# A change to a kernel

A Trainium2 kernel in raw Bass. Each change is traced through the code before it is run; then its result is given, and at the end why.

## The inputs

The reference program's inputs, by name, type and shape:

~~~text
x: float32 [12500, 256]
src: int32 [200000]
dst: int32 [200000]
L0_gnn_W: float32 [256, 512]
L0_gnn_b: float32 [256]
L0_ffn_router_w: float32 [8, 256]
L0_ffn_w1: float32 [8, 256, 256]
L0_ffn_b1: float32 [8, 256]
L0_ffn_w2: float32 [8, 256, 256]
L0_ffn_b2: float32 [8, 256]
~~~

## The kernel

This version passes the check below. Parts that the changes do not touch are left out, as marked.

~~~python
import concourse.bass as bass
from concourse import mybir
from concourse.alu_op_type import AluOpType as ALU
from contextlib import ExitStack
P = 128
N = 12500
D = 256
E = 8
EDGES = 200000
T = (N + P - 1) // P
TAIL = N - (T - 1) * P
NP = T * P
CH = 125
NCH = EDGES // CH
GC = 32
# ... lines 16 to 22 stand in the diff
PA = ND + 1
KP, KR = 100, 4
H1, H2 = 4, 25
TP = H1 * H2
assert TP >= T
KEY = 16384
B = 7
NB = T // B
G = E * (E - 1) // 2
NT = (N + G * (P - 1)) // P
# ... lines 33 to 38 left out
BLK = 9
PAIRS = T // 2
# ... lines 41 to 43 left out
ROUTED = [(n, min(RG, T - n)) for n in range(0, T, RG)]
PIECES = [(n, B) for n in range(0, T - B, B)] + [(91, 4), (95, 3)]
TURNED = [(n, t, min(2, first + more - t)) for n, (first, more) in enumerate(PIECES) for t in range(first, first + more, 2)]
# ... lines 47 to 53 left out
class Count:
    def __init__(self, eng, sem):
        self.eng, self.sem, self.base, self.n = eng, sem, 0, 0
    def start(self, base):
        self.base, self.n = base, 0
    def done(self, instruction):
        instruction.then_inc(self.sem, 1)
        self.n += 1
    def settle(self):
        self.eng.wait_ge(self.sem, self.base + self.n)
def gnn_moe(nc, x, src_cols, edge_rows, wg, bg, rw, w1, b1, w2, b2, out):
    f32, f16, bf16, i32, u16, u8 = (mybir.dt.float32, mybir.dt.float16, mybir.dt.bfloat16, mybir.dt.int32, mybir.dt.uint16,
                               mybir.dt.uint8)
    ACT = mybir.ActivationFunctionType
    AX = mybir.AxisListType
    ds = bass.ds
# ... lines 70 to 74 left out
    with ctx:
        def sb(name, shape, dt):
            return ctx.enter_context(nc.sbuf_tensor(name, shape, dt))
        def sem(name):
            return ctx.enter_context(nc.semaphore(name))
        big = sb("big", [P, T * D * 4], u8)
# ... lines 81 to 90 left out
        rstd = sb("rstd", [P, T], f32)
        nmr = sb("nmr", [P, T], f32)
# ... lines 93 to 100 left out
        mvb = sb("mvb", [P, 2, 2, 2], f32)
        stdb = sb("stdb", [P, 2, 2], f32)
        sumb = sb("sumb", [P, 2, 2], f32)
        negm = sb("negm", [P, 2, 2], f32)
# ... lines 105 to 116 left out
        pow2 = sb("pow2", [P, NG], i32)
# ... lines 118 to 123 left out
        class Arena:
            def __init__(self, base, size):
                self.at, self.base, self.size = 0, base, size
            def take(self, shape, dt):
                n = SIZE[dt]
                for s in shape[1:]:
                    n *= s
                a = self.base[0:shape[0], self.at:self.at + n].bitcast(dt)
                self.at += (n + 31) // 32 * 32
                assert self.at <= self.size, self.at
                names = "abcdef"[:len(shape) - 1]
                if len(names) > 1:
                    a = a.rearrange(f"p ({' '.join(names)}) -> p {' '.join(names)}",
                                    **{k: s for k, s in zip(names, shape[1:])})
                return a
        xs = Arena(big, T * D * 4).take([P, T, D], f32)
        one = Arena(arena, arena_bytes)
        lo7 = one.take([CH, NCH], bf16)
        hi1 = one.take([CH, NCH], bf16)
        hi2 = one.take([CH, NCH], bf16)
        prep = Arena(arena, arena_bytes)
        prep.at = one.at
        srcs = prep.take([CH, NCH], i32)
        part = prep.take([CH, NCH], i32)
        oh_lo = one.take([CH, GC, P, 2], bf16)
        oh_hi = one.take([CH, GC, TP, 2], bf16)
# ... lines 150 to 156 stand in the diff
        xl = one.take([P, 2, 2 * D], f16)
        pb = one.take([P, 2, 2 * D], f32)
        wst = one.take([P, 2, 2 * D], f32)
        wgf = wst.rearrange("p k d -> p (k d)")
        onesh = one.take([P, P], f16)
# ... lines 162 to 167 stand in the diff
        found = two.take([P, B, CH], f32)
        wm = two.take([P, B], f32)
        wmi = two.take([P, B], i32)
        wabs = two.take([P, B], f32)
        pg = two.take([P, 2, B, D], f32)
        tT = two.take([P, 2, 2 * D], f32)
        b2t = two.take([P, E, D], f32)
        three = Arena(big, T * D * 4)
# ... lines 176 to 187 left out
        base = three.take([64, T], bf16)
# ... lines 189 to 205 left out
        four = Arena(arena, arena_bytes)
# ... lines 207 to 213 left out
        bank = [ctx.enter_context(nc.psum_tensor(f"bank{i}", [P, 512], f32)) for i in range(8)]
        s_src, s_small, s_wg = sem("s_src"), sem("s_small"), sem("s_wg")
        wgs_ready, s_edges, keys_ready, s_keys = sem("wgs_ready"), sem("s_edges"), sem("keys_ready"), sem("s_keys")
        s_x = [sem(f"s_x{i}") for i in range(NB // 2)]
        s_wst = [sem("s_wst0"), sem("s_wst1")]
        w_prep = sem("w_prep")
        zeroed, iota_ready, consts_ready = sem("zeroed"), sem("iota_ready"), sem("consts_ready")
# ... lines 221 to 228 stand in the diff
        brow_zeroed, bparts_ready, s_brows = sem("brow_zeroed"), sem("bparts_ready"), sem("s_brows")
        agg_stored = [sem("agg_stored0"), sem("agg_stored1")]
        s_brow = sem("s_brow")
        cid_ready, scaled = sem("cid_ready"), sem("scaled")
        er_full = [sem("er_full0"), sem("er_full1")]
# ... lines 234 to 256 left out
        x_chunk = T // len(s_x)
# ... lines 258 to 265 left out
        def wait_tile(eng, semaphore, i, u, more):
# ... lines 267 to 289 left out
        def word(eng, k):
            return eng.value_load(tab[0:1, ds(k, 1)])
# ... lines 292 to 299 left out
        def _(sp):
            def load_x(c):
                n = x_chunk if c < len(s_x) - 1 else x_chunk - 1
                sp.dma_start(xs[:, c * x_chunk:c * x_chunk + n, :], tokens(x, c * x_chunk, n)).then_inc(s_x[c], 16)
            sp.dma_start(srcs, src_cols).then_inc(s_src, 16)
            sp.wait_ge(s_src, 16)
            sp.dma_start(bgs[:, :], bg.rearrange("(a d) -> a d", a=1).broadcast_to([P, D])).then_inc(s_small, 16)
            load_x(0)
            sp.dma_start(wgf, wg).then_inc(s_wg, 16)
            sp.dma_start(rws[:, :, :].rearrange("p a e -> p (a e)"), rw).then_inc(s_small, 16)
            sp.dma_start(b1s[:, :, :].rearrange("p a e -> p (a e)"), b1).then_inc(s_small, 16)
            for q in range(4):
                sp.dma_start(keys[q], key_part(edge_rows, q)).then_inc(s_edges, 16)
            load_x(1)
            sp.wait_ge(s_small, 48)
            sp.dma_start(agg_rows[NP:NP + P, :], bgs[:, :]).then_inc(s_brow, 16)
            sp.wait_ge(brow_zeroed, 1)
# ... lines 317 to 326 stand in the diff
            def store_agg(i, k):
                sp.wait_ge(agg_copied, i + 1)
                sp.dma_start(agg_rows[ds(2 * i * P, 2 * P), :].rearrange("(k p) d -> p k d", p=P),
                             pb[:, k, :].rearrange("p (k d) -> p k d", k=2)).then_inc(agg_stored[k], 16)
            def store_and_load(i, k, w, e):
                store_agg(i, k)
                sp.wait_ge(w_prep, i - IB)
                load_weight(w, e, k)
            sp.wait_ge(keys_ready, 1)
            for q in range(4):
                sp.dma_start(key_part(key_rows, q), keys[q]).then_inc(s_keys, 16)
            sp.wait_ge(wgs_ready, 1)
            for k in range(2):
                load_weight(w1, k, k)
            with sp.Fori(0, (IB - 1) // 2) as j:
                for k in range(2):
                    store_agg(2 * j + k, k)
            for i in range(IB - 1, IB + 1):
# ... lines 345 to 350 stand in the diff
            sp.wait_ge(w_prep, 2 * E)
            sp.wait_ge(cid_ready, 1)
            sp.wait_ge(agg_stored[0], 16 * (T // 4 + 1))
            sp.wait_ge(agg_stored[1], 16 * (T // 4))
            sp.dma_start(b2t.rearrange("p e d -> p (e d)"),
                         b2.rearrange("(a e) d -> a (e d)", a=1).broadcast_to([P, E * D])).then_inc(s_b2, 16)
            for n, (first, more) in enumerate(PIECES):
                sp.wait_ge(t_ready, first + more)
                sp.dma_start(tok_rows[first * P:(first + more) * P, 0:D].rearrange("(s p) d -> p s d", p=P),
                             t32[:, n % 2, 0:more, :]).then_inc(rows_stored[n % 2], 16)
            sp.wait_ge(meta_ready, 1)
            sp.dma_start(tok_rows[:, D:ROW].rearrange("(t p) m -> p t m", p=P), meta[:, :, :]).then_inc(meta_stored, 16)
            for k in range(DEPTH):
                sp.wait_ge(out_stored[k], 16 * len(range(k, NT, DEPTH)))
        @block.gpsimd
        def _(pool):
            did = Count(pool, pool_done)
            gp = nc.gpsimd
            gp.iota(iota, [[1, P], [0, 2]], 0, 0, allow_small_or_imprecise_dtypes=True).then_inc(iota_ready, 1)
            gp.memset(brow, 0.0).then_inc(brow_zeroed, 1)
            for j in range(GC):
# ... lines 372 to 379 stand in the diff
            did.done(gp.memset(identh[:, :], 0.0))
# ... lines 381 to 387 stand in the diff
            gp.iota(kcode, [[KEY, CH]], KEY, 0, allow_small_or_imprecise_dtypes=True).then_inc(consts3_ready, 1)
            did.done(gp.memset(tri, 1.0))
            gp.memset(ones, 1.0).then_inc(consts3_ready, 1)
            did.done(gp.memset(qr[:, :], 1.0))
            did.settle()
            gp.memset(qr[0:32, :], float(P)).then_inc(consts3_ready, 1)
            gp.iota(iota2[:, :, :], [[1, P], [0, 2]], 0, 0, allow_small_or_imprecise_dtypes=True).then_inc(consts3_ready, 1)
            gp.iota(tval[:, :], [[1, T]], 0, 0, allow_small_or_imprecise_dtypes=True).then_inc(consts3_ready, 1)
            did.done(gp.memset(identg[:, :, :], 0.0))
            gp.iota(jrow[:, :], [[1, NT]], 0, 0, allow_small_or_imprecise_dtypes=True).then_inc(consts3_ready, 1)
            gp.iota(pone[:, :], [[1, 1]], 1, 1, allow_small_or_imprecise_dtypes=True).then_inc(consts3_ready, 1)
            did.done(gp.memset(steps[:, 0:1], 0.0))
            did.done(gp.memset(steps[:, 1:2], 1.0))
            gp.iota(rank, [[-1, E]], E, 0, allow_small_or_imprecise_dtypes=True).then_inc(consts3_ready, 1)
            did.settle()
            gp.affine_select(out=tri, in_=tri, compare_op=ALU.is_gt, fill=0.0, base=0,
                             pattern=[[1, P]], channel_multiplier=-1).then_inc(consts3_ready, 1)
            for first in (0, 32):
                did.done(gp.affine_select(out=identg[:, :, :], in_=identg[:, :, :], compare_op=ALU.not_equal, fill=1.0,
                                          base=-first, pattern=[[-1, G], [0, 2]], channel_multiplier=1))
                did.settle()
            g = -1
            for a in range(E - 1):
                g += E - 1 - a
                change = float(a + 3 - E) if a < E - 2 else 0.0
# ... lines 413 to 429 left out
            for n, (first, more) in enumerate(PIECES):
                pool.wait_ge(gat_ready, (first + more - 1) // B + 1)
                if n >= 2:
                    pool.wait_ge(pg_used, n - 1)
                for s in range(more):
                    t = first + s
                    gp.indirect_dma_start(pg[:, n % 2, s, :], None, agg_rows,
                                          bass.IndirectOffsetOnAxis(gat[:, t:t + 1], 0)).then_inc(pg_full[n % 2], 16)
            def gather_tile(j):
                gp.indirect_dma_start(xg[:, j % DEPTH, :], None, tok_rows,
# ... lines 440 to 446 left out
            for j in range(NT):
                pool.wait_ge(o_ready, j + 1)
                gp.indirect_dma_start(out, bass.IndirectOffsetOnAxis(gidx[:, j:j + 1], 0), ob[:, j % DEPTH, :], None,
                                      bounds_check=N - 1, oob_is_err=False).then_inc(out_stored[j % DEPTH], 16)
                if j + DEPTH < NT:
                    gather_tile(j + DEPTH)
# ... lines 453 to 464 stand in the diff
            adid = Count(act, act_done)
            spare = meta[:, :, :].rearrange("p t m -> p (t m)").bitcast(bf16)
            junk = [spare[:, n * D:(n + 1) * D] for n in range(3)] + [mv[:, :, :].rearrange("p t m -> p (t m)").bitcast(bf16)[:, 0:D]]
            def row(t):
                return xs[:, ds(t, 1), :].rearrange("p a d -> p (a d)")
            def sums(p, k):
                for h in range(2):
                    last = sc.activation(junk[h], row(2 * p + h), ACT.Identity, accum_out=sumb[:, k, h:h + 1])
                return last
            def means(k):
                adid.done(sc.activation(negm[:, k, :], sumb[:, k, :], ACT.Copy, scale=-1.0 / D))
            def squares(p, k):
                for h in range(2):
                    last = sc.activation(junk[2 + h], row(2 * p + h), ACT.Square, bias=negm[:, k, h:h + 1],
                                         accum_out=sqb[:, k, h:h + 1])
                return last
            def root(k):
                sc.activation(stdb[:, k, :], sqb[:, k, :], ACT.Sqrt, bias=eps[:, :], scale=1.0 / D).then_inc(std_ready, 1)
            def deviation(p, k):
                act.wait_ge(var_ready, p - PA + 1)
                sc.activation(stdb[:, k, :], mvb[:, k, :, 1], ACT.Sqrt, bias=eps[:, :]).then_inc(std_ready, 1)
            def take_self(i, k):
# ... lines 487 to 493 stand in the diff
                                  bias=nmr[:, ds(t, 1)], scale=rstd[:, ds(t, 1)]).then_inc(xn_ready, 1)
            def take_high(i, k, first):
                act.wait_ge(xt_ready, i + 1)
                if not first:
                    act.wait_ge(g_ready, i - 1)
                sc.activation(xh[:, k, :], bank[k][:, :], ACT.Copy).then_inc(xh_ready, 1)
            def take_low(i, k, first):
# ... lines 501 to 503 left out
                sc.activation(xl[:, k, :], bank[7][:, :], ACT.Copy).then_inc(xl_ready, 1)
            def take_products(i, k, first):
# ... lines 506 to 508 left out
                sc.activation(pb[:, k, :], bank[5 + k][:, :], ACT.Copy, scale=1.0 / SCALE).then_inc(agg_copied, 1)
            def high_weight(m, k, ws, e):
                act.wait_ge(s_wst[k], 8 * (m - k) + 16)
                for c in range(2):
                    last = sc.activation(ws[0][c][:, ds(e, 1), :].rearrange("p e f -> p (e f)"),
                                         wst[:, k, c * D:(c + 1) * D], ACT.Copy, scale=SCALE)
                last.then_inc(w_high, 1)
# ... lines 516 to 542 stand in the diff
                    take_self(i, k)
                if not known or 0 <= i + 1 < T // 2:
                    take_low(i + 1, 1 - k, known and i + 1 < 2)
                if ws is not None:
                    high_weight(d - ND, 1 - k, ws, e)
            act.wait_ge(s_x[0], 16)
# ... lines 549 to 561 stand in the diff
            for c in range(1, 2 * PA // x_chunk + 1):
                act.wait_ge(s_x[c], 16)
            with act.Fori(2, ND // 2) as j:
                for k in range(2):
                    act_pair(2 * j + k, k)
            act_pair(ND - 1, (ND - 1) % 2)
            for m in range(E):
                act_pair(ND + m, (ND + m) % 2, groups=False, ws=w1s, e=m)
            act.wait_ge(s_keys, 64)
            for m in range(E, 2 * E):
                act_pair(ND + m, (ND + m) % 2, groups=False, ws=w2s, e=m - E)
            for d in range(ND + 2 * E, T // 2 + LAG):
                act_pair(d, d % 2, groups=False)
            def copy_transposed(m):
# ... lines 576 to 579 left out
                sc.activation(tT[:, m % 2, 0:n * D], bank[m % 2][:, 0:n * D], ACT.Copy).then_inc(ttc_ready, 1)
            m = 0
            for n, (first, more) in enumerate(PIECES):
                if n == 2:
                    act.wait_ge(s_b2, 16)
                    flat = b2t.rearrange("p e d -> p (e d)")
                    sc.activation(flat, flat, ACT.Copy, scale=SCALE).then_inc(b2_scaled, 1)
                act.wait_ge(var_ready, T // 2 - PA + n + 1)
                sc.activation(std[:, first:first + more], mv[:, first:first + more, 1], ACT.Sqrt,
                              bias=eps[:, :]).then_inc(std_ready, 1)
                act.wait_ge(ln_ready, T // 2 + n + 1)
                if n >= 2:
                    act.wait_ge(rows_stored[n % 2], 16 * (n // 2))
                for s in range(more):
                    t = first + s
                    sc.activation(t32[:, n % 2, s, :], xs[:, t, :], ACT.Identity, bias=nmr[:, t:t + 1],
                                  scale=rstd[:, t:t + 1]).then_inc(t_ready, 1)
# ... lines 597 to 604 left out
            sc.activation(e2v, m2, ACT.Exp).then_inc(lexp_ready, 1)
            for k in range(PAIRS // OB):
# ... lines 607 to 609 left out
                sc.activation(onval[:, k % 2, 0, :, :, :].rearrange("p t j q -> p (t j q)"),
                              onhi[:, k % 2, :, :, :].rearrange("p t j q -> p (t j q)"), ACT.Copy,
                              scale=pone[:, :]).then_inc(onval_ready, 1)
            act.wait_ge(tab_ready, 1)
            act.wait_ge(b2_scaled, 1)
            def high_tokens(i, u):
                wait_tile(act, xd_ready, i, u, 1)
                wait_tile(act, h_ready, i, u, -3)
                sc.activation(xth[:, u % 4, :], bank[u % 2][:, 0:2 * P], ACT.Copy).then_inc(xth_ready, 1)
            def high_hidden(i, u):
                wait_tile(act, gelu_ready, i, u, 1)
                wait_tile(act, y_ready, i, u, -3)
                sc.activation(hh[:, u % 4, :], h32[:, u % 2, :], ACT.Copy).then_inc(hh_ready, 1)
            def gelu(i, u, e):
                wait_tile(act, h_ready, i, u, 1)
                wait_tile(act, hl_ready, i, u, -1)
                for x in range(2):
                    for f in range(2):
                        at = (2 * x + f) * P
                        last = sc.activation(h32[:, u % 2, at:at + P], bank[2 + u % 2][:, at:at + P], ACT.Gelu,
                                             bias=b1s[:, ds(e[x], 1), f], scale=1.0 / SCALE)
                last.then_inc(gelu_ready, 1)
            def first_bias(i, u, e):
                if not isinstance(i, int) or i > 0:
                    act.wait_ge(out_stored[u], 16 * i)
                sc.activation(ob[:, u, :], b2t[:, ds(e[0], 1), :].rearrange("p a d -> p (a d)"), ACT.Identity,
                              bias=xg[:, u, D + 1:D + 2], scale=xg[:, u, D + 2:D + 3]).then_inc(bias_ready, 1)
# ... lines 637 to 642 left out
                    e = experts_of(known, u if j is None else j)
                    first_bias(i, u, e)
                    gelu(i, u, e)
            schedule(act, act_step)
        @block.tensor
        def _(pe):
            mm = nc.tensor.matmul
            pe.wait_ge(consts_ready, 7)
# ... lines 651 to 657 stand in the diff
                        last = mm(bank[4][:, h * TP:(h + 1) * TP], oh_lo[:, at, :, c % 2], oh_hi[:, at, :, c % 2],
                                  start=(c == 0), stop=(c == GC - 1))
                    last.then_inc(onehots_used, 1)
            def node_linear(i, k, first, early):
                pe.wait_ge(xl_ready, i + 1)
                if not first:
                    if early:
                        pe.wait_ge(self_taken, i - 1)
                    elif i >= IB + 2:
                        pe.wait_ge(self_added, i - IB - 1)
# ... lines 668 to 670 left out
                for h in range(2):
                    mm(bank[5 + k][:, h * D:(h + 1) * D], onesh, brow, start=True, stop=False)
                    if early:
                        mm(bank[2 + k][:, h * D:(h + 1) * D], idents[:, :],
                           xs[:, ds(2 * i + h, 1), :].rearrange("p a d -> p (a d)"), start=True, stop=False)
                    n = 0
                    for c in range(2):
                        for a, w in ((xh, 0), (xh, 1), (xl, 0)):
                            for to, half in ((bank[2 + k], 0), (bank[5 + k], 1)):
                                last = mm(to[:, h * D:(h + 1) * D], a[:, k, h * D + c * P:h * D + (c + 1) * P],
                                          wgs[:, w, c, half * D:(half + 1) * D],
                                          start=(not early and half == 0 and n == 0), stop=(n == 5))
                            n += 1
                last.then_inc(g_ready, 1)
            def node_transposes(i, k, first):
# ... lines 686 to 688 left out
                for h in range(2):
                    for c in range(2):
                        last = mm(bank[k][:, h * D + c * P:h * D + (c + 1) * P], xn[:, k, h, c * P:(c + 1) * P],
                                  ident[:, :], start=True, stop=True)
                last.then_inc(xt_ready, 1)
            def node_rest(i, k, first=False):
                if not first:
                    pe.wait_ge(xl_ready, i)
                for h in range(2):
                    for c in range(2):
                        mm(bank[7][:, h * D + c * P:h * D + (c + 1) * P], xn[:, k, h, c * P:(c + 1) * P],
                           ident[:, :], start=(h == 0 and c == 0), stop=False)
                pe.wait_ge(xh_ready, i + 1)
                mm(bank[7][:, :], nidenth[:, :], xh[:, k, :], start=False, stop=True).then_inc(rest_ready, 1)
            def pe_pair(d, k, groups=True):
                known = isinstance(d, int)
                i = d - LAG
                if groups:
                    groups_of_chunks(d)
                if not known or 0 <= i + 1 < T // 2:
                    node_transposes(i + 1, 1 - k, known and i + 1 < 2)
                if not known or i >= 0:
                    node_linear(i, k, known and i < 2, groups)
                if not known or 0 <= i + 1 < T // 2:
                    node_rest(i + 1, 1 - k, known and i + 1 < 1)
            pe_pair(0, 0)
            pe.wait_ge(s_brows, 48)
            for d in range(1, 4):
                pe_pair(d, d % 2)
            with pe.Fori(2, ND // 2) as j:
                for k in range(2):
                    pe_pair(2 * j + k, k)
            pe_pair(ND - 1, (ND - 1) % 2)
            for d in range(ND, T // 2 + LAG):
                pe_pair(d, d % 2, groups=False)
            pe.wait_ge(consts3_ready, 10)
            def logit(m):
                n, first, more = TURNED[m]
                pe.wait_ge(ttc_ready, m + 1)
                for h in range(more):
                    t = first + h
                    to = bank[LBANK[t // RG]][:, t % RG * E:(t % RG + 1) * E]
                    for c in range(2):
                        last = mm(to, tT[:, m % 2, h * D + c * P:h * D + (c + 1) * P], rws[:, c, :],
                                  start=(c == 0), stop=(c == 1))
                last.then_inc(lg_ready, 1)
            for m, (n, first, more) in enumerate(TURNED):
# ... lines 736 to 748 left out
            def count(n):
                pe.wait_ge(hot_ready, n + 1)
                first, more = ROUTED[n]
# ... lines 752 to 766 left out
            mm(bank[2][0:G, 100:101], tri[0:G, 0:G], ntb[:, 0:1], start=True, stop=True).then_inc(start_ready, 1)
# ... lines 768 to 809 left out
            def tile_hidden(i, u, parts):
                wait_tile(pe, xtl_ready, i, u, 1)
                wait_tile(pe, gelu_ready, i, u, -1)
                for x in range(2):
                    for f in range(2):
                        at = (2 * x + f) * P
# ... lines 816 to 822 left out
            def tile_out(i, u, parts):
                wait_tile(pe, hl_ready, i, u, 1)
                wait_tile(pe, o_ready, i, u, -1)
                for x in range(2):
                    to = bank[4 + u % 2][:, x * D:(x + 1) * D]
                    n = 0
                    for c in range(2):
                        for a, w in ((hh, 0), (hl, 0), (hh, 1)):
                            at = (2 * x + c) * P
# ... lines 832 to 843 left out
        def _(dve):
            ve = nc.vector
            did = Count(dve, vec_done)
            def step(instruction):
                did.done(instruction)
                did.settle()
# ... lines 850 to 856 left out
            did.done(ve.scalar_tensor_tensor(hi2, part, -float(H2), srcs, ALU.mult, ALU.add))
            def linear_weights():
                dve.wait_ge(s_small, 48)
                step(ve.tensor_scalar(brest, bgs[0:1, :], SCALE, None, ALU.mult))
                for n in range(3):
                    step(ve.tensor_copy(bpart[:, n, :], brest))
                    if n < 2:
                        step(ve.tensor_tensor(brest, brest, bpart[:, n, :], ALU.subtract))
                dve.sem_inc(bparts_ready, 1)
                dve.wait_ge(s_wg, 16)
                step(ve.tensor_scalar(wgf, wgf, SCALE, None, ALU.mult))
                step(ve.tensor_copy(wgs[:, 0, :, :].rearrange("p a b -> p (a b)"), wgf))
                ve.tensor_tensor(wgs[:, 1, :, :].rearrange("p a b -> p (a b)"), wgf,
                                 wgs[:, 0, :, :].rearrange("p a b -> p (a b)"), ALU.subtract).then_inc(wgs_ready, 1)
            def edge_keys():
                dve.wait_ge(s_edges, 64)
                dve.wait_ge(consts3_ready, 10)
                for q in range(4):
                    dst = keys[q].rearrange("p (r c) -> p r c", r=KR)[:, :, CH:2 * CH]
                    last = ve.tensor_tensor(dst, dst, kcode[0:KP, :].unsqueeze(1).broadcast_to([KP, KR, CH]), ALU.add)
                last.then_inc(keys_ready, 1)
            def statistics(p, k):
                for h in range(2):
                    last = ve.bn_stats(bst3[:, 2 * k + h, :], xs[:, ds(2 * p + h, 1), :].rearrange("p a d -> p (a d)"))
                did.done(last)
            def variance(k):
# ... lines 883 to 897 stand in the diff
                of = slice(h * GC // 2, (h + 1) * GC // 2)
# ... lines 899 to 919 stand in the diff
                ve.scalar_tensor_tensor(xp, bank[2 + k][:, :], 1.0 / SCALE, xp, ALU.mult, ALU.add
                                        ).then_inc(self_added, 1)
            def low_weight(m, k, ws, e):
                dve.wait_ge(w_high, m + 1)
                for c in range(2):
                    high, low = (ws[n][c][:, ds(e, 1), :].rearrange("p e f -> p (e f)") for n in range(2))
                    last = ve.scalar_tensor_tensor(low, wst[:, k, c * D:(c + 1) * D], SCALE, high, ALU.mult, ALU.subtract)
                last.then_inc(w_prep, 1)
# ... lines 928 to 958 stand in the diff
            per = 3
            for d in range(4):
                edge_step(d, d % 2, did.base + did.n)
            before = did.base + did.n - 4 * per
            with dve.Fori(2, ND // 2) as j:
# ... lines 964 to 972 stand in the diff
                    variance((d + 1) % 2)
                if d - LAG - 1 >= IB:
                    add_self(d - LAG - 1, (d - LAG - 1) % 2)
                m = d - ND - 1
# ... lines 977 to 997 stand in the diff
            for b in range(NB):
                of = slice(b * B, (b + 1) * B)
                dve.wait_ge(er_full[b % 2], 16 * B * (b // 2 + 1))
                for s in range(B):
                    t = b * B + s
                    last = ve.scalar_tensor_tensor(found[:, s, :], er[:, b % 2, s, 0:CH], nid[:, t:t + 1],
                                                   er[:, b % 2, s, CH:2 * CH], ALU.is_equal, ALU.mult)
                step(last)
                dve.sem_inc(er_used, 1)
                step(ve.tensor_reduce(wm, found, AX.X, ALU.max))
                ve.tensor_copy(wmi, wm)
                step(ve.tensor_scalar(wabs, wm, 0.0, float(NP), ALU.is_equal, ALU.mult))
                step(ve.tensor_scalar(wmi, wmi, KEY - 1, None, ALU.bitwise_and))
                ve.tensor_tensor(gat[:, of], wmi, wabs, ALU.add).then_inc(gat_ready, 1)
                for d in steps_left[2 * b + 2:2 * b + 4]:
                    node_step(d)
            def route(c):
                first, n = ROUTED[c]
                dve.wait_ge(lg_ready, turned(first + n))
                of, pairs_of = slice(first, first + n), slice(first // 2, (first + n) // 2)
                def wide(a):
                    return a[:, of].unsqueeze(2).broadcast_to([P, n, E])
                rk = rank.unsqueeze(1).broadcast_to([P, n, E])
                logit = bank[LBANK[c]][:, 0:n * E].rearrange("p (t e) -> p t e", e=E)
# ... lines 1022 to 1042 left out
                ve.tensor_tensor(hot[:, pairs_of, :, :], iota2[:, 1:G + 1, :].unsqueeze(1).broadcast_to([P, n // 2, G, 2]),
                                 pidp[:, of].rearrange("p (t q) -> p t q", q=2).unsqueeze(2).broadcast_to([P, n // 2, G, 2]),
                                 ALU.is_equal).then_inc(hot_ready, 1)
            dve.wait_ge(self_added, T // 2 - IB)
            for n, (first, more) in enumerate(PIECES):
                of = slice(first, first + more)
# ... lines 1049 to 1060 left out
                dve.wait_ge(std_ready, T // 2 + n + 1)
                step(ve.reciprocal(rstd[:, of], std[:, of]))
                ve.scalar_tensor_tensor(nmr[:, of], mv[:, of, 0], -1.0, rstd[:, of], ALU.mult, ALU.mult
                                        ).then_inc(ln_ready, 1)
# ... lines 1065 to 1108 left out
            ve.tensor_tensor(spread, identg[:, :, :].unsqueeze(1).broadcast_to([64, PAIRS, G, 2]),
                             base.rearrange("p (t q) -> p t q", q=2).unsqueeze(2).broadcast_to([64, PAIRS, G, 2]),
                             ALU.mult).then_inc(spread_ready, 1)
# ... lines 1112 to 1114 left out
            for n, first in enumerate(range(0, PAIRS, BLK)):
                of = slice(first, min(first + BLK, PAIRS))
# ... lines 1117 to 1129 left out
            for k in range(PAIRS // OB):
# ... lines 1131 to 1139 left out
                ve.tensor_tensor(onval[:, k % 2, 1, :, :, :], high, two(tval, k).broadcast_to([P, OB, NT, 2]),
                                 ALU.mult).then_inc(on_ready, 1)
# ... lines 1142 to 1158 left out
            def low_hidden(i, u):
                wait_tile(dve, hh_ready, i, u, 1)
                wait_tile(dve, y_ready, i, u, -3)
                ve.tensor_tensor(hl[:, u % 4, :], h32[:, u % 2, :], hh[:, u % 4, :], ALU.subtract).then_inc(hl_ready, 1)
            def second_bias(i, u, e):
                wait_tile(dve, bias_ready, i, u, 1)
                ve.scalar_tensor_tensor(ob[:, u, :], b2t[:, ds(e[1], 1), :].rearrange("p a d -> p (a d)"),
                                        xg[:, u, D + 3:D + 4], ob[:, u, :], ALU.mult, ALU.add).then_inc(biases_ready, 1)
# ... lines 1167 to 1170 left out
            def first_expert(i, u):
                wait_tile(dve, y_ready, i, u, 1)
                wait_tile(dve, res_ready, i, u, 1)
                ve.scalar_tensor_tensor(ob[:, u, :], bank[4 + u % 2][:, 0:D], xg[:, u, D + 2:D + 3], ob[:, u, :],
                                        ALU.mult, ALU.add).then_inc(oa_ready, 1)
            def second_expert(i, u):
                wait_tile(dve, oa_ready, i, u, 1)
                ve.scalar_tensor_tensor(ob[:, u, :], bank[4 + u % 2][:, D:2 * D], xg[:, u, D + 3:D + 4], ob[:, u, :],
                                        ALU.mult, ALU.add).then_inc(o_ready, 1)
            dve.wait_ge(tab_ready, 1)
            dve.wait_ge(b2_scaled, 1)
            def dve_step(i, u, j, known):
                this, done = j is None or 0 <= j < NT, j is None or 0 <= j - 2 < NT
# ... lines 1184 to 1221 left out
~~~

## The check

Each version is built for the chip and then run in the instruction-level simulator with its race detector on. The run must end, and the outputs must be finite and agree with the reference within bounds. A version can fail by a data race, a semaphore race, a deadlock, NaN or inf, wrong values, a read of memory that it has not written, or a refusal by the build. The simulator fills memory that was never written with NaN and refuses most reads of bytes that still belong to an earlier tile.

## Change 1, to the kernel above

~~~diff
--- before.py
+++ after.py
@@ -16,7 +16,8 @@
 NG = NCH // GC
 BITS = 7
 EXP0 = 16
-POW0 = 4 * 6
+POW0 = 4 * 6 + 1
+KEPT = 70
 ND = NG // 2
 LAG = 2
 IB = ND - LAG
@@ -150,7 +151,6 @@
         oh_1 = one.take([CH, GC, H1, 2], bf16)
         oh_2 = one.take([CH, GC, H2, 2], bf16)
         weigh = one.take([CH, GC, H1, 2], bf16)
-        vbuf = one.take([P, NG, T], u16)
         iota = one.take([P, P, 2], bf16)
         xn = one.take([P, 2, 2, D], f32)
         xh = one.take([P, 2, 2 * D], f16)
@@ -162,6 +162,9 @@
         brow = one.take([P, D], f16)
         bpart = xn[0:1, 0, :, :].rearrange("p a d -> p (a d)").bitcast(f16)[:, 0:3 * D].rearrange("p (n d) -> p n d", d=D)
         brest = pb[0:1, 0, 0:D]
+        late = Arena(big, T * D * 4)
+        late.at = KEPT * D * 4
+        vbuf = late.take([P, NG, T], f32)
         two = Arena(arena, arena_bytes)
         t32 = Arena(arena, arena_bytes).take([P, 2, B, D], f32)
         er = two.take([P, 2, B, 2 * CH], i32)
@@ -221,8 +224,7 @@
         pool_done, vec_done, act_done = sem("pool_done"), sem("vec_done"), sem("act_done")
         self_taken = sem("self_taken")
         std_ready, ln_ready, var_ready = sem("std_ready"), sem("ln_ready"), sem("var_ready")
-        onehots_ready, onehots_used, last_ready, last_taken = (sem("onehots_ready"), sem("onehots_used"),
-                                                               sem("last_ready"), sem("last_taken"))
+        onehots_ready, onehots_used = sem("onehots_ready"), sem("onehots_used")
         xn_ready, xt_ready, xh_ready, xl_ready = sem("xn_ready"), sem("xt_ready"), sem("xh_ready"), sem("xl_ready")
         rest_ready, w_high = sem("rest_ready"), sem("w_high")
         g_ready, self_added, agg_copied = sem("g_ready"), sem("self_added"), sem("agg_copied")
@@ -317,10 +319,8 @@
             sp.wait_ge(bparts_ready, 1)
             for n in range(3):
                 sp.dma_start(brow[n:n + 1, :], bpart[:, n, :]).then_inc(s_brows, 16)
-            for c in range(2, len(s_x)):
+            for c in range(2, KEPT // x_chunk):
                 load_x(c)
-            sp.wait_ge(zeroed, 1)
-            sp.dma_start(xs[0:TAIL, T - 1, :], x[(T - 1) * P:N, :]).then_inc(s_x[-1], 16)
             def load_weight(w, e, k):
                 sp.dma_start(wst[:, k, :].rearrange("p (c f) -> p c f", c=2),
                              w[ds(e, 1), :, :].rearrange("e (c k) f -> k (e c) f", k=P)).then_inc(s_wst[k], 16)
@@ -345,6 +345,11 @@
                 store_agg(i, i % 2)
             for i in range(IB + 1, IB + 2 * E - 1):
                 m = i - IB + 1
+                if i == IB + 3:
+                    sp.wait_ge(zeroed, 1)
+                    for c in range(KEPT // x_chunk, len(s_x)):
+                        load_x(c)
+                    sp.dma_start(xs[0:TAIL, T - 1, :], x[(T - 1) * P:N, :]).then_inc(s_x[-1], 16)
                 store_and_load(i, i % 2, (w1, w2)[m // E], m % E)
             for i in range(IB + 2 * E - 1, T // 2):
                 store_agg(i, i % 2)
@@ -372,8 +377,7 @@
                 gp.memset(weigh.rearrange("p (g c) h q -> p g c h q", g=2)[:, :, j // 2, :, j % 2],
                           2.0 ** (BITS * j + EXP0 - 127)).then_inc(iota_ready, 1)
             gp.memset(onesh, 1.0).then_inc(consts_ready, 1)
-            did.done(gp.iota(pow2[:, :].bitcast(f32), [[1, NG]], POW0 // 4, 0, allow_small_or_imprecise_dtypes=True))
-            gp.memset(xs[:, T - 1, :], 0.0).then_inc(zeroed, 1)
+            did.done(gp.iota(pow2[:, :].bitcast(f32), [[4, NG]], POW0, 0, allow_small_or_imprecise_dtypes=True))
             gp.memset(eps[:, :], EPS).then_inc(iota_ready, 1)
             gp.iota(nid[:, :], [[P, T]], 0, 1, allow_small_or_imprecise_dtypes=True).then_inc(consts_ready, 1)
             did.done(gp.memset(ident[:, :], 0.0))
@@ -381,7 +385,7 @@
             did.done(gp.memset(nidenth[:, :], 0.0))
             did.done(gp.memset(idents[:, :], 0.0))
             did.settle()
-            gp.tensor_scalar(pow2[:, :], pow2[:, :].bitcast(f32), float(4 << 23), None, ALU.mult).then_inc(consts_ready, 1)
+            gp.tensor_scalar(pow2[:, :], pow2[:, :].bitcast(f32), float(1 << 23), None, ALU.mult).then_inc(consts_ready, 1)
             for m, v in ((ident, 1.0), (identh, 1.0), (nidenth, -1.0), (idents, SCALE)):
                 gp.affine_select(out=m[:, :], in_=m[:, :], compare_op=ALU.not_equal, fill=v, base=0,
                                  pattern=[[-1, P]], channel_multiplier=1).then_inc(consts_ready, 1)
@@ -453,12 +457,13 @@
         @block.scalar
         def _(act):
             sc = nc.scalar
-            def scale_groups(d):
-                act.wait_ge(last_taken, d + 1)
+            def take_groups(d):
+                act.wait_ge(onehots_used, 2 * d + 2)
+                sums = bank[4][:, 0:2 * TP].bitcast(u16).rearrange("p (g t h) -> p g t h", g=2, h=2)
                 for h in range(2):
                     g = 2 * d + h
-                    v = vbuf[:, ds(g, 1), :].rearrange("p a t -> p (a t)")
-                    last = sc.activation(v.bitcast(bf16), v, ACT.Copy, scale=pow2[:, ds(g, 1)].bitcast(f32))
+                    last = sc.activation(vbuf[:, ds(g, 1), :].rearrange("p a t -> p (a t)"), sums[:, h, 0:T, 1], ACT.Copy,
+                                         scale=pow2[:, ds(g, 1)].bitcast(f32))
                 last.then_inc(scaled, 1)
             act.wait_ge(iota_ready, 2 + GC)
             act.wait_ge(consts_ready, 7)
@@ -487,7 +492,6 @@
                 sc.activation(xs[:, ds(2 * i, 2), :].rearrange("p a d -> p (a d)"), bank[2 + k][:, :], ACT.Copy,
                               scale=1.0 / SCALE).then_inc(self_taken, 1)
             def normalise(i, k):
-                act.wait_ge(ln_ready, i + 1)
                 for h in range(2):
                     t = 2 * i + h
                     sc.activation(xn[:, k, h, :], xs[:, ds(t, 1), :].rearrange("p a d -> p (a d)"), ACT.Identity,
@@ -516,27 +520,29 @@
             def act_pair(d, k, groups=True, ws=None, e=None):
                 known = isinstance(d, int)
                 i = d - LAG
+                ahead = groups and (not known or d + 2 < PA)
+                if ahead:
+                    adid.start(before_pairs + 3 * d)
+                    adid.done(sums(d + 2, k))
+                if not groups and (not known or d + 1 < T // 2):
+                    deviation(d + 1, 1 - k)
                 if groups:
-                    adid.start(4 + 2 * d)
-                    last = squares(d + 1, 1 - k)
-                    if not known or d + 2 < PA:
-                        last = sums(d + 2, k)
-                    adid.done(last)
-                    adid.settle()
-                    root(1 - k)
-                elif not known or d + 1 < T // 2:
-                    deviation(d + 1, 1 - k)
-                if groups and (not known or d >= 1):
-                    scale_groups(d - 1)
+                    take_groups(d)
                 if not known or 0 <= i + 1 < T // 2:
                     take_high(i + 1, 1 - k, known and i + 1 < 2)
-                if known and d == ND - 1:
-                    scale_groups(d)
+                if ahead:
+                    adid.settle()
+                if not known or d < T // 2:
+                    act.wait_ge(ln_ready, d + 1)
+                if ahead:
+                    means(k)
+                    adid.settle()
                 if not known or d < T // 2:
                     normalise(d, k)
-                if groups and (not known or d + 2 < PA):
-                    means(k)
+                if ahead:
+                    adid.done(squares(d + 2, k))
                     adid.settle()
+                    root(k)
                 if not known or i >= 0:
                     take_products(i, k, known and i < 2)
                 if groups and (not known or i >= 0):
@@ -549,13 +555,17 @@
             adid.done(sums(0, 0))
             adid.settle()
             means(0)
-            adid.settle()
-            squares(0, 0)
             adid.done(sums(1, 1))
             adid.settle()
-            root(0)
             means(1)
             adid.settle()
+            adid.done(squares(0, 0))
+            adid.settle()
+            root(0)
+            adid.done(squares(1, 1))
+            adid.settle()
+            root(1)
+            before_pairs = adid.n
             act.wait_ge(s_brows, 48)
             for d in range(4):
                 act_pair(d, d % 2)
@@ -651,7 +661,7 @@
             def groups_of_chunks(d):
                 pe.wait_ge(onehots_ready, d + 1)
                 if not isinstance(d, int) or d > 0:
-                    pe.wait_ge(last_taken, d)
+                    pe.wait_ge(scaled, d)
                 for h in range(2):
                     for c in range(GC):
                         at = (h * GC + c) // 2
@@ -883,15 +893,18 @@
                 for h in range(2):
                     last = ve.bn_aggr(mvb[:, k, h, :], bst3[:, 2 * k + h, :])
                 last.then_inc(var_ready, 1)
-            def layer_norm(p, k, early):
+            def early_reciprocal(p, k):
+                dve.wait_ge(std_ready, p + 1)
+                did.done(ve.reciprocal(rstd[:, ds(2 * p, 2)], stdb[:, k, :]))
+            def early_mean(p, k):
+                of = ds(2 * p, 2)
+                ve.tensor_tensor(nmr[:, of], negm[:, k, :], rstd[:, of], ALU.mult).then_inc(ln_ready, 1)
+            def layer_norm(p, k):
                 of = ds(2 * p, 2)
                 dve.wait_ge(std_ready, p + 1)
                 step(ve.reciprocal(rstd[:, of], stdb[:, k, :]))
-                if early:
-                    ve.tensor_tensor(nmr[:, of], negm[:, k, :], rstd[:, of], ALU.mult).then_inc(ln_ready, 1)
-                else:
-                    ve.scalar_tensor_tensor(nmr[:, of], mvb[:, k, :, 0], -1.0, rstd[:, of], ALU.mult, ALU.mult
-                                            ).then_inc(ln_ready, 1)
+                ve.scalar_tensor_tensor(nmr[:, of], mvb[:, k, :, 0], -1.0, rstd[:, of], ALU.mult, ALU.mult
+                                        ).then_inc(ln_ready, 1)
             def pairs(table, d):
                 return table[:, ds(2 * d * GC, 2 * GC)].rearrange("p (c q) -> p c q", q=2).unsqueeze(2)
             def low_onehots(d, h):
@@ -899,21 +912,19 @@
                 ve.tensor_tensor(oh_lo[:, of, :, :], iota[0:CH, :, :].unsqueeze(1).broadcast_to([CH, GC // 2, P, 2]),
                                  lo7[:, ds((2 * d + h) * GC, GC)].rearrange("p (c q) -> p c q", q=2).unsqueeze(2)
                                  .broadcast_to([CH, GC // 2, P, 2]), ALU.is_equal)
-            def high_onehots(d):
-                ve.tensor_tensor(oh_1, iota[0:CH, 0:H1, :].unsqueeze(1).broadcast_to([CH, GC, H1, 2]),
-                                 pairs(hi1, d).broadcast_to([CH, GC, H1, 2]), ALU.is_equal)
-                step(ve.tensor_tensor(oh_2, iota[0:CH, 0:H2, :].unsqueeze(1).broadcast_to([CH, GC, H2, 2]),
-                                      pairs(hi2, d).broadcast_to([CH, GC, H2, 2]), ALU.is_equal))
+            def first_high(d):
+                did.done(ve.tensor_tensor(oh_1, iota[0:CH, 0:H1, :].unsqueeze(1).broadcast_to([CH, GC, H1, 2]),
+                                          pairs(hi1, d).broadcast_to([CH, GC, H1, 2]), ALU.is_equal))
+            def second_high(d):
+                ve.tensor_tensor(oh_2, iota[0:CH, 0:H2, :].unsqueeze(1).broadcast_to([CH, GC, H2, 2]),
+                                 pairs(hi2, d).broadcast_to([CH, GC, H2, 2]), ALU.is_equal)
+            def weigh_high():
                 did.done(ve.tensor_tensor(oh_1, oh_1, weigh, ALU.mult))
             def high_products():
                 for a in range(H1):
                     last = ve.tensor_tensor(oh_hi[:, :, a * H2:(a + 1) * H2, :], oh_2,
                                             oh_1[:, :, a:a + 1, :].broadcast_to([CH, GC, H2, 2]), ALU.mult)
                 last.then_inc(onehots_ready, 1)
-            def take_groups(d):
-                sums = bank[4][:, 0:2 * TP].bitcast(u16).rearrange("p (g t h) -> p g t h", g=2, h=2)
-                ve.tensor_scalar(vbuf[:, ds(2 * d, 2), :], sums[:, :, 0:T, 1], 7, None,
-                                 ALU.logical_shift_right).then_inc(last_taken, 1)
             def add_self(i, k):
                 dve.wait_ge(g_ready, i + 1)
                 xp = xs[:, ds(2 * i, 2), :].rearrange("p a d -> p (a d)")
@@ -928,31 +939,38 @@
             latest, chunk = latest_chunk[:, 0, :], latest_chunk[:, 1, :]
             def edge_step(d, k, base):
                 known = isinstance(d, int)
+                more = not known or d < ND - 1
                 did.start(base)
                 high_products()
-                if not known or d < ND - 1:
+                early_reciprocal(d, k)
+                if more:
                     dve.wait_ge(onehots_ready, d + 1)
-                    high_onehots(d + 1)
-                layer_norm(d, k, True)
+                    first_high(d + 1)
+                    second_high(d + 1)
+                dve.wait_ge(vec_done, base + 1)
+                early_mean(d, k)
+                if more:
+                    did.settle()
+                    weigh_high()
                 if known and d == 0:
                     linear_weights()
                 if known and d == 1:
                     edge_keys()
-                if known and d == ND - 1:
+                if more:
+                    for h in range(2):
+                        dve.wait_ge(onehots_used, 2 * d + 1 + h)
+                        low_onehots(d + 1, h)
+                    did.settle()
+                else:
                     dve.wait_ge(scaled, ND - 1)
-                    did.done(ve.tensor_reduce(latest, vbuf[:, 0:NG - 2, :].bitcast(bf16).rearrange("p g t -> p t g"),
-                                              AX.X, ALU.max))
-                else:
-                    dve.wait_ge(onehots_used, 2 * d + 1)
-                    low_onehots(d + 1, 0)
-                dve.wait_ge(onehots_used, 2 * d + 2)
-                take_groups(d)
-                if not known or d < ND - 1:
-                    low_onehots(d + 1, 1)
+                    did.done(ve.tensor_reduce(latest, vbuf[:, 0:NG - 2, :].rearrange("p g t -> p t g"), AX.X, ALU.max))
             dve.wait_ge(iota_ready, 2 + GC)
             dve.wait_ge(consts_ready, 7)
             did.settle()
-            high_onehots(0)
+            first_high(0)
+            second_high(0)
+            did.settle()
+            weigh_high()
             for h in range(2):
                 low_onehots(0, h)
             did.settle()
@@ -964,9 +982,12 @@
                 for k in range(2):
                     edge_step(2 * j + k, k, before + per * (2 * j + k))
             edge_step(ND - 1, (ND - 1) % 2, before + per * (ND - 1))
-            for c in range(len(s_x)):
-                dve.wait_ge(s_x[c], 16 if c < len(s_x) - 1 else 32)
+            for c in range(KEPT // x_chunk):
+                dve.wait_ge(s_x[c], 16)
             def node_step(d):
+                for c in range(KEPT // x_chunk, len(s_x)):
+                    if 2 * (d + 1) == c * x_chunk:
+                        dve.wait_ge(s_x[c], 16 if c < len(s_x) - 1 else 32)
                 if d + 1 < T // 2:
                     statistics(d + 1, (d + 1) % 2)
                     did.settle()
@@ -977,21 +998,27 @@
                 if 0 <= m < 2 * E:
                     low_weight(m, m % 2, (w1s, w2s)[m // E], m % E)
                 if d < T // 2:
-                    layer_norm(d, d % 2, d < PA)
+                    if d < PA:
+                        early_reciprocal(d, d % 2)
+                        did.settle()
+                        early_mean(d, d % 2)
+                    else:
+                        layer_norm(d, d % 2)
             dve.wait_ge(scaled, ND)
             did.settle()
             for g in (NG - 2, NG - 1):
-                step(ve.tensor_tensor(latest, latest, vbuf[:, g, :].bitcast(bf16), ALU.max))
+                step(ve.tensor_tensor(latest, latest, vbuf[:, g, :], ALU.max))
             group_of, field = gat, field_of[:, :]
             bits = latest.bitcast(i32)
             step(ve.tensor_scalar(group_of[:, :], bits, 25, None, ALU.logical_shift_right))
-            step(ve.tensor_scalar(group_of[:, :], group_of[:, :], float((POW0 + 4) // 4), 0.0, ALU.subtract, ALU.max))
+            step(ve.tensor_scalar(group_of[:, :], group_of[:, :], float((POW0 + 7 + 4) // 4), 0.0, ALU.subtract, ALU.max))
             step(ve.tensor_scalar(bits, bits, 0x01FF0000, 128 << 23, ALU.bitwise_and, ALU.bitwise_or))
             step(ve.tensor_scalar(chunk, latest, 8.0, float(EXP0), ALU.mult, ALU.subtract))
             step(ve.tensor_scalar(field, chunk, 293.0, None, ALU.mult))
             step(ve.tensor_scalar(field, field, 11, None, ALU.logical_shift_right))
             step(ve.scalar_tensor_tensor(cid[:, :], group_of[:, :], float(GC), field, ALU.mult, ALU.add))
             dve.sem_inc(cid_ready, 1)
+            ve.memset(xs[:, T - 1, :], 0.0).then_inc(zeroed, 1)
             steps_left = list(range(ND, T // 2 + LAG + 1))
             for d in steps_left[:2]:
                 node_step(d)
~~~

### Trace

1. The hunks in order:
 - Constants: POW0 goes from 24 to 25, and KEPT=70 is new.
 - vbuf leaves arena `one` (u16) and returns in `big` as f32 at byte 70·1024.
 - `last_taken` is dropped.
 - SP loads chunks 2..4 early, and chunks 5, 6 and the tail at i == IB+3 behind `zeroed`.
 - Pool's pow2 scaling changes, and its memset of tile 97 is dropped.
 - ACT: `take_groups` reads bank 4, and `act_pair` and its prologue are reordered.
 - PE waits `scaled` instead of `last_taken`.
 - DVE: the reciprocal/mean and high one-hot steps are split, per-chunk x waits are added, `zeroed` moves here, and the decode constant changes.

2. Numbers: T=98, TAIL=84, NG=50, ND=25, IB=23, PA=26, NB=14, seven s_x, x_chunk=14. KEPT//14=5, so chunks 0..4 hold tiles 0..69. vbuf needs 50·98·4=19600 bytes against 28·1024=28672 left in `big`, so it covers tiles 70..89.

3. Does removing vbuf from `one` slide live buffers under `two`? In `one`, lo7/hi1/hi2 end at 9600, oh_lo at 25984, oh_hi at 38784, oh_1 at 39296, oh_2 at 42496, weigh at 43008. Then iota is 43008..43520, xn 43520..47616, xh to 49664, xl to 51712, pb to 55808, wst to 59904.
 In `two`, er ends at 14016, found at 17536, the three small ones at 17632, pg at 31968, tT at 36064, b2t at 44256. So b2t newly covers iota and 736 bytes of xn.
 b2t is written only by SP's DMA after `sp.wait_ge(cid_ready, 1)` and both `agg_stored` waits (400 and 384, all 49 stores). The last store follows agg_copied 49, hence g_ready 49, hence node_linear(48), which PE issues after node_rest(48), the last reader of xn. iota's readers precede cid_ready on DVE. The overlap is dead memory by then. `four` is left out; its layout cannot be checked here.

4. Who orders vbuf against x? ACT writes vbuf and increments `scaled`. DVE waits `scaled` ND, reduces, and settles every step. It then issues `ve.memset(xs[:, T - 1, :], 0.0).then_inc(zeroed, 1)`, and SP waits `zeroed` before load_x(5), load_x(6) and the tail. Before `zeroed` x accesses stop below tile 70: sums reach pair 25 (tile 51), and statistics(26), issued after it, reads tiles 52, 53. This is ordered. s_x[6] gets 13 tiles plus the tail, 32 in all, which DVE waits for at 2(d+1)=84, d=41; chunk 5 is waited for at d=34. Rows 84..127 of tile 97 reach statistics(48) through zeroed, SP and s_x[6].

5. Can SP's wait at i=26 close a cycle? Reaching it needs agg_copied 26 (act_pair(27)) and w_prep 2 (node_step(27)). high_weight(2) in act_pair(27) needs load m=2, issued at i=24, before the wait. DVE raises `zeroed` before any node_step, and needs only `scaled` 25 and chunks 0..4. Chunk 5 is first needed at node_step(34). No cycle is found.

6. Bank 4: PE waits `scaled` ≥ d before group pair d. ACT waits `onehots_used` 2d+2 and increments `scaled` on its second activation; ACT is FIFO by the Trainium skill's PSUM page. DVE no longer reads the group sums from the bank. The u16 read at the upper half of each word is legal: that page allows ScalarE to read any dtype at element alignment. The output is f32 in SBUF.

7. Are the values still decodable? weigh exponents give e = 16+7j+r, so e lies in 16..239. The upper half-word is 128e plus 7 mantissa bits, in [2^11, 2^15). pow2[g] has biased exponent 4g+25, so v has biased exponent 4g+36..4g+39; shifting by 25 gives g+9, and (25+7+4)//4=9. At g=49 the exponent is at most 235 and the pow2 integer is 221·2^23, below 2^31. A zero sum yields group 0 through the max. Distinct groups stay monotone under the maximum, a factor of 16 apart.
 The kept bits give e plus a truncated fraction. Does the fraction push the chunk up? Overshoot requires 3(j+1) ≥ 293δ. For e<32, δ≥1/8 gives 36 against 9; for e<128, δ≥1/2 gives 146 against 48; above that δ=1 gives 293 against 96. The field stays j with room for rounding.

8. ACT counting: the prologue does six `adid.done`, so before_pairs=6. Each ahead pair does sums, means, squares = 3, matching `3 * d`. Ahead holds for d=0..23, covering pairs 2..25, and with roots 0 and 1 std_ready reaches 26.
 Slot reuse at d=4, k=0: sums(6) rewrites sumb[0], whose reader means(4) settled in act_pair(2). means(6) rewrites negm[0] after `ln_ready` 5, so early_mean(4) has read it. squares(6) and root rewrite sqb and stdb after the same wait, which implies reciprocal(4) and root(4) are complete. At d=24 nothing is ahead; act_pair(25) runs deviation(26) into stdb[0] after ln_ready 25. Closed.

9. The wait leaving `normalise` reappears as `act.wait_ge(ln_ready, d + 1)` before it, under d < 49. xn slot reuse still follows take_low(d-2), which waited for rest_ready.

10. DVE counting: reciprocal, first_high, weigh_high = 3 = `per`. At d=4 the reciprocal raises vec_done to base+1 and early_mean waits for it; settle at base+2 covers first_high before weigh_high; settle at base+3 ends the step, so the next base is exact. linear_weights' extra steps at d=0 enter `before` through did.n. oh_1 is rewritten only after onehots_ready d+1; each oh_lo half after onehots_used 2d+1+h; oh_hi after 2d+2. The d=24 reduce reads groups 0..47 after `scaled` 24, and groups 48, 49 after 25.

11. ACT–PE–DVE loop at d=10: take_groups(10) needs PE's groups 10, first in pe_pair(10). pe_pair(9) needs take_high(8) from act_pair(9) and xl of pair 7 from act_pair(8). DVE's edge_step(10) needs std_ready 11, raised in act_pair(8), groups 9 for its high_products, and groups 10, which those products release, only for low_onehots(11). Everything points backwards. At the start, act waits for s_brows while edge_step(0) needs only std_ready 1 from ACT, so bparts_ready comes.

12. Pool counts hold: consts_ready 1+1+1+4=7, iota_ready 34. Whether left-out ACT lines use `adid` after the loop is not visible.

13. The riskiest access is the late x load over vbuf, closed by `sp.wait_ge(zeroed, 1)` behind DVE's settled maxima. Next is b2t over xn, closed by the agg_stored waits. No fault was reached; the forecast is a pass, with some doubt for the left-out arena and ACT lines.

Verdict before the run: it passes the check (chance of passing: 82 in 100).

### Result

The version passed the check. It also gave the right result on a Trainium2 chip.

## Why change 1 passed

A near version failed with a data race:

~~~text
PsumBankConflict: PSUM bank conflict (core 0): PE WRITE(bank4) and the earlier Activation READ(bank4) both use PSUM bank 4, partitions 0-31, and nothing orders them: the earlier instruction is Activation instruction #24 and engine PE is only synchronized with Activation instructions through #9.
Prior Instruction I-1923 : ACT Activation out=[dt.float32@big_set+18018:[[25088, 128], [1, 98]]] in=[dt.uint16@bank4_set+201:[[1024, 128], [2, 98]], 0, dt.float32@pow2_set+1:[[50, 128], [1, 1]], 0] func=ActivationFunctionType.Copy  update:S[scaled]++1
[cut]
~~~

From that version to this one:

~~~diff
--- before.py
+++ after.py
@@ -458,7 +458,7 @@
         def _(act):
             sc = nc.scalar
-            def take_groups(d, k):
+            def take_groups(d):
                 act.wait_ge(onehots_used, 2 * d + 2)
-                sums = bank[4][:, 2 * k * TP:2 * (k + 1) * TP].bitcast(u16).rearrange("p (g t h) -> p g t h", g=2, h=2)
+                sums = bank[4][:, 0:2 * TP].bitcast(u16).rearrange("p (g t h) -> p g t h", g=2, h=2)
                 for h in range(2):
                     g = 2 * d + h
@@ -527,10 +527,8 @@
                 if not groups and (not known or d + 1 < T // 2):
                     deviation(d + 1, 1 - k)
-                if groups and (not known or d >= 1):
-                    take_groups(d - 1, 1 - k)
+                if groups:
+                    take_groups(d)
                 if not known or 0 <= i + 1 < T // 2:
                     take_high(i + 1, 1 - k, known and i + 1 < 2)
-                if known and d == ND - 1:
-                    take_groups(d, k)
                 if ahead:
                     adid.settle()
@@ -661,12 +659,12 @@
             mm = nc.tensor.matmul
             pe.wait_ge(consts_ready, 7)
-            def groups_of_chunks(d, k):
+            def groups_of_chunks(d):
                 pe.wait_ge(onehots_ready, d + 1)
-                if not isinstance(d, int) or d > 1:
-                    pe.wait_ge(scaled, d - 1)
+                if not isinstance(d, int) or d > 0:
+                    pe.wait_ge(scaled, d)
                 for h in range(2):
                     for c in range(GC):
                         at = (h * GC + c) // 2
-                        last = mm(bank[4][:, (2 * k + h) * TP:(2 * k + h + 1) * TP], oh_lo[:, at, :, c % 2], oh_hi[:, at, :, c % 2],
+                        last = mm(bank[4][:, h * TP:(h + 1) * TP], oh_lo[:, at, :, c % 2], oh_hi[:, at, :, c % 2],
                                   start=(c == 0), stop=(c == GC - 1))
                     last.then_inc(onehots_used, 1)
@@ -717,5 +715,5 @@
                 i = d - LAG
                 if groups:
-                    groups_of_chunks(d, k)
+                    groups_of_chunks(d)
                 if not known or 0 <= i + 1 < T // 2:
                     node_transposes(i + 1, 1 - k, known and i + 1 < 2)
~~~

The easiest place to break is PSUM bank 4. `take_groups` now reads it on ACT, and PE writes the next pair of groups into the same columns. Two lines alternate them: ACT waits `act.wait_ge(onehots_used, 2 * d + 2)`, and `groups_of_chunks(d)` waits `pe.wait_ge(scaled, d)` for every d > 0. `scaled` rises on the second activation of each pair, so PE starts pair d only after the reads of pair d-1 have ended.

The near version gave pairs alternate column halves, `(2 * k + h) * TP`, and let PE wait only `scaled, d - 1`, starting at d > 1. Its message names ACT reading `bank4_set+201` into `big_set+18018` with `pow2_set+1`. Recounted, 18018 is 70·256 + 98, so the read is group 1 of pair 0. The PE write is not named in the printed part; it is likely pair 1, which had no `scaled` wait at all.

Disjoint columns do not help. The message counts by bank and partitions 0-31, and the skill's PSUM page likewise says that two engines on one bank and quadrant collide even at disjoint columns. On this rule message and page agree. The near version on a chip: not run.

The trace in hindsight. The forecast was right. Step 6 decided it: PE's wait on `scaled` and ACT's wait on `onehots_used` alternate the two engines on bank 4, although step 13 ranked the late x load as riskier.

Step 7 is false in "for e<128, δ≥1/2 gives 146 against 48": for e from 32 to 63 the kept bits allow δ = 1/4, so 73 against 21. Its conclusion stands.

Step 3 is false in "b2t is written only by SP's DMA": ACT also rescales it in place with `sc.activation(flat, flat, ACT.Copy, scale=SCALE)`. That write follows `act.wait_ge(s_b2, 16)`, so it comes after the DMA and the step's ordering stands.

Step 9 rests on the left-out wait inside `take_low`; step 12's remark on ACT counts and step 3's on `four` concern left-out lines. The pass shows that none of these three failed in the simulator, and the correct chip result agrees.

To carry over. When the reader of a PSUM bank moves to another engine, check that the next matmul into that bank waits for the latest read to finish; alternating column halves within one bank does not replace that wait.
